# A change to a kernel

A Trainium2 kernel in Tile. Each change is traced through the code before it is run; then its result is given, and at the end why.

## The inputs

From the reference program:

~~~python
kernel_name = 'mk_prb_d1_jaxref_r4_e43d69'
_drawn_inputs = setup_inputs
def setup_inputs(seed: int=0):
    np.random.seed(seed)
    _w = jnp.asarray
    def _L0_attn_setup():
        import jax, jax.numpy as jnp
        import numpy as np
        import math
        D_MODEL = 256
        NUM_HEADS = 16
        D_HEAD = D_MODEL // NUM_HEADS
        N_FREQ = D_HEAD // 2 + 1
        COMPRESSION_RATIO = 0.5
        def _spectral_filter(t, mask):
            tf = jnp.fft.rfft(t, axis=-1)
            tf = tf * mask
            return jnp.fft.irfft(tf, n=t.shape[-1], axis=-1).astype(t.dtype)
        key = jax.random.key(seed)
        k_x, k_qkv, k_out, k_b, k_m = jax.random.split(key, 5)
        B, S = (2, 512)
        x = jax.random.normal(k_x, (B, S, D_MODEL), dtype=jnp.float32)
        w_qkv = jax.random.normal(k_qkv, (D_MODEL, 3 * D_MODEL), dtype=jnp.float32) / math.sqrt(D_MODEL)
        w_out = jax.random.normal(k_out, (D_MODEL, D_MODEL), dtype=jnp.float32) / math.sqrt(D_MODEL)
        b_out = jax.random.normal(k_b, (D_MODEL,), dtype=jnp.float32) * 0.01
        init_logit = math.log(COMPRESSION_RATIO / (1.0 - COMPRESSION_RATIO))
        mask_logits = init_logit + 0.1 * jax.random.normal(k_m, (N_FREQ,), dtype=jnp.float32)
        return {'x': x, 'w_qkv': w_qkv, 'w_out': w_out, 'b_out': b_out, 'mask_logits': mask_logits}
    _L0_attn_in = _L0_attn_setup()
    def _L0_ffn_setup():
        import jax, jax.numpy as jnp
        import numpy as np
        import math
        BETA = 0.9
        THRESHOLD = 1.0
        NUM_STEPS = 5
        ALPHA = 2.0
        @jax.custom_vjp
        def spike_fn(u):
            return (u > 0).astype(u.dtype)
        def _spike_fwd(u):
            return (spike_fn(u), u)
        def _spike_bwd(u, g):
            s = jnp.pi / 2.0 * ALPHA * u
            return (g * (ALPHA / 2.0) / (1.0 + s * s),)
        spike_fn.defvjp(_spike_fwd, _spike_bwd)
        key = jax.random.key(seed)
        k1, k2, k3 = jax.random.split(key, 3)
        n_embd = 256
        x = jax.random.normal(k1, (4, 512, n_embd), dtype=jnp.float32)
        W_fc = jax.random.normal(k2, (4 * n_embd, n_embd), dtype=jnp.float32) / math.sqrt(n_embd)
        W_proj = jax.random.normal(k3, (n_embd, 4 * n_embd), dtype=jnp.float32) / math.sqrt(4 * n_embd)
        return {'x': x, 'W_fc': W_fc, 'W_proj': W_proj}
    _L0_ffn_in = _L0_ffn_setup()
    _d = {'L0_attn_x': _L0_attn_in['x'], 'L0_attn_w_qkv': _L0_attn_in['w_qkv'], 'L0_attn_w_out': _L0_attn_in['w_out'], 'L0_attn_b_out': _L0_attn_in['b_out'], 'L0_attn_mask_logits': _L0_attn_in['mask_logits'], 'L0_ffn_W_fc': _L0_ffn_in['W_fc'], 'L0_ffn_W_proj': _L0_ffn_in['W_proj']}
    _x0 = _d['L0_attn_x']
    _d['L0_attn_x'] = jax.random.normal(jax.random.fold_in(jax.random.key(seed), 1), (2, 2048, 256), dtype=_x0.dtype)
    del _x0
    return _d
def setup_inputs(seed=0):
    import zlib
    import numpy as np
    out = dict(_drawn_inputs(seed))
    spreads = {}
    factors = {'L0_attn_b_out': 7.009, 'L0_attn_mask_logits': 35.705}
    for name, (base, spread) in spreads.items():
        noise = np.random.default_rng([zlib.crc32(name.encode()), seed]).standard_normal(out[name].shape)
        drawn = base * np.exp(spread * noise) if base else spread * noise
        out[name] = jnp.asarray(drawn.astype(out[name].dtype))
    for name, factor in factors.items():
        out[name] = (out[name] * factor).astype(out[name].dtype)
    return out
~~~

## The kernel

This version passes the check below.

~~~python
from contextlib import ExitStack
import concourse.bass as bass
import concourse.tile as tile
from concourse import mybir
from concourse.bass import ds
from concourse.masks import make_identity
from concourse._compat import with_exitstack
F32 = mybir.dt.float32
F32R = mybir.dt.float32r
BF16 = mybir.dt.bfloat16
I32 = mybir.dt.int32
AF = mybir.ActivationFunctionType
ALU = mybir.AluOpType
AX = mybir.AxisListType
PSUM = bass.MemoryType.PSUM
DRAM = bass.MemoryType.DRAM
P = 128
B, S, D = 2, 2048, 256
H, DH = 16, 16
FF = 4 * D
NBLK = B * S // 512
NFP = FF // 256
VW = H * 17 + 15
EPS = 1e-5
MSLACK = 0.505
MLIMIT_BITS = 0x42000000
@with_exitstack
def tile_spectral_attention_spiking_ffn(
    ctx: ExitStack,
    tc: tile.TileContext,
    x: bass.AP,
    wqk_t: bass.AP,
    wv: bass.AP,
    w_out: bass.AP,
    b_out: bass.AP,
    logits: bass.AP,
    wfc_t: bass.AP,
    wpr_t: bass.AP,
    dft: bass.AP,
    pick: bass.AP,
    blk: bass.AP,
    out: bass.AP,
):
    nc = tc.nc
    V, A, G, T, SP = nc.vector, nc.scalar, nc.gpsimd, nc.tensor, nc.sync
    ORDERED = {T.engine, A.engine, V.engine, G.engine, SP.engine}
    def f(t):
        return t.bitcast(F32)
    const = ctx.enter_context(tc.tile_pool(name="const", bufs=1))
    dram = ctx.enter_context(tc.tile_pool(name="dram", bufs=1, space=DRAM))
    ps2 = ctx.enter_context(tc.tile_pool(name="ps2", bufs=3, space=PSUM))
    ps1 = ctx.enter_context(tc.tile_pool(name="ps1", bufs=1, space=PSUM))
    def psum2():
        return ps2.tile([P, 2, 512], F32, tag="ps2", name="ps2")
    def psum1(tag):
        return ps1.tile([P, 512], F32, tag=tag, name=tag)
    qkh = [dram.tile([4 * P, S], F32, tag=f"qkh{b}", name=f"qkh{b}") for b in range(B)]
    qkl = [dram.tile([4 * P, S], F32, tag=f"qkl{b}", name=f"qkl{b}") for b in range(B)]
    mhl = [dram.tile([H, 2, S], F32, tag=f"mhl{b}", name=f"mhl{b}") for b in range(B)]
    xtd = dram.tile([D, B * S], F32, tag="xtd", name="xtd")
    resd = dram.tile([B * S, D], F32, tag="resd", name="resd")
    atd = [[dram.tile([H, DH + 1, 1024], F32, tag=f"atd{b}{h}", name=f"atd{b}{h}") for h in range(2)]
           for b in range(B)]
    ident = const.tile([P, P], F32, tag="ident", name="ident")
    make_identity(nc, ident)
    vaug = [const.tile([P, S // P, VW], F32, tag=f"vaug{b}", name=f"vaug{b}") for b in range(B)]
    bias_o = const.tile([P, D], F32, tag="bias_o", name="bias_o")
    wo_h = const.tile([P, 2, D], F32R, tag="wo_h", name="wo_h")
    wo_l = const.tile([P, 2, D], F32R, tag="wo_l", name="wo_l")
    wfc_h = const.tile([P, 2, FF], F32R, tag="wfc_h", name="wfc_h")
    wfc_l = const.tile([P, 2, FF], F32R, tag="wfc_l", name="wfc_l")
    wpr_h = const.tile([P, 8, D], F32R, tag="wpr_h", name="wpr_h")
    wpr_l = const.tile([P, 8, D], F32R, tag="wpr_l", name="wpr_l")
    y0 = [const.tile([P, 512], F32, tag=f"y0{i}", name=f"y0{i}") for i in range(2)]
    qst = [const.tile([P, 1024], F32R, tag=f"qst{i}", name=f"qst{i}") for i in range(2)]
    kst = [const.tile([P, S], F32R, tag=f"kst{i}", name=f"kst{i}") for i in range(2)]
    wa = tc.alloc_tile_pool(name="wa", bufs=1)
    wk = tc.alloc_tile_pool(name="wk", bufs=2)
    def load_x(n):
        t = wk.tile([P, 4, D], F32, tag="x", name="x", bufs=3)
        SP.dma_start(t[:], x[n * 512:(n + 1) * 512, :].rearrange("(t p) d -> p t d", p=P))
        return t
    ordered = tc.manual_schedule(engines=ORDERED)
    ordered.__enter__()
    xs = {0: load_x(0)}
    lg = wa.tile([9, 1], F32, tag="lg", name="lg")
    A.dma_start(lg[:], logits[:])
    pk = wa.tile([9, P], F32, tag="pk", name="pk")
    A.dma_start(pk[:], pick[:])
    gd = wa.tile([P, P], F32, tag="gd", name="gd")
    A.dma_start(gd[:], dft[:])
    wraw = wk.tile([P, 4, D], F32, tag="h0", name="wraw")
    SP.dma_start(wraw[:], wqk_t.rearrange("(m p) d -> p m d", p=P))
    wvr = wk.tile([P, 4, D], F32, tag="h0", name="wraw")
    SP.dma_start(wvr[:, 0:2, :], wv.rearrange("(c p) n -> p c n", p=P))
    xs[1] = load_x(1)
    bkf = wa.tile([P, 32], F32, tag="bkf", name="bkf")
    SP.dma_start(bkf[:], blk[:])
    xs[2] = load_x(2)
    def layernorm(n, eng):
        xt = xs.pop(n)
        st = wk.tile([P, 4, 6], F32, tag="st", name="st")
        mv = wk.tile([P, 4, 2], F32, tag="mv", name="mv")
        for t in range(4):
            V.bn_stats(st[:, t, :], xt[:, t, :])
            V.bn_aggr(mv[:, t, :], st[:, t, :])
        sm = wk.tile([P, 4, 4], F32, tag="sm", name="sm")
        var, rt, t1, nm = sm[:, 0, :], sm[:, 1, :], sm[:, 2, :], sm[:, 3, :]
        V.tensor_scalar(var, mv[:, :, 1], EPS, None, ALU.add)
        A.activation(rt, var, AF.Sqrt)
        V.tensor_scalar(nm, mv[:, :, 0], -1.0, None, ALU.mult)
        V.reciprocal(rt, rt)
        V.tensor_tensor(t1, rt, rt, ALU.mult)
        V.tensor_tensor(t1, t1, var, ALU.mult)
        V.tensor_scalar(t1, t1, -0.5, 1.5, ALU.mult, ALU.add)
        V.tensor_tensor(rt, rt, t1, ALU.mult)
        for t in range(4):
            eng.tensor_scalar(xt[:, t, :], xt[:, t, :], nm[:, t:t + 1], rt[:, t:t + 1],
                              ALU.add, ALU.mult)
        return xt
    A.activation(lg[:], lg[:], AF.Exp, scale=-1.0)
    V.tensor_scalar(lg[:], lg[:], 1.0, None, ALU.add)
    V.reciprocal(lg[:], lg[:])
    pm = psum1("acc")
    T.matmul(pm[:, 0:1], pk[:], lg[:], start=True, stop=True)
    mg = wa.tile([P, P], F32, tag="mg", name="mg")
    mk = wa.tile([P, 1], F32, tag="mk", name="mk")
    V.tensor_copy(mk[:], pm[:, 0:1])
    V.tensor_scalar(mg[:], gd[:], mk[:], None, ALU.mult)
    pm = psum1("misc")
    T.matmul(pm[:, :P], gd[:], mg[:], start=True, stop=True)
    xn = {0: layernorm(0, V)}
    cf = wa.tile([P, P], F32, tag="cf", name="cf")
    A.copy(cf[:], pm[:, :P])
    def split_raw(raw, hi, lo):
        A.copy(hi, raw)
        G.tensor_tensor(lo, raw, f(hi), ALU.subtract)
    def load_split(src, hi, lo):
        raw = wk.tile([P, 4, D], F32, tag="h0", name="wraw").rearrange("p a b -> p (a b)")
        raw = raw[:, :src.shape[1] * src.shape[2]].rearrange("p (a b) -> p a b", a=src.shape[1])
        SP.dma_start(raw, src)
        return lambda: split_raw(raw, hi, lo)
    wv_h = wa.tile([P, 2, D], F32R, tag="wv_h", name="wv_h")
    wv_l = wa.tile([P, 2, D], F32R, tag="wv_l", name="wv_l")
    bk = wa.tile([P, 32], BF16, tag="bk", name="bk")
    def transpose_x(n, xt):
        pt = psum2()
        for c in range(2):
            for t in range(4):
                T.transpose(pt[:, c, t * P:(t + 1) * P], xt[:, t, c * P:(c + 1) * P], ident[:])
        xh = wk.tile([P, 2, 512], F32R, tag="xh", name="xh")
        xl = wk.tile([P, 2, 512], F32R, tag="xl", name="xl")
        A.copy(xh[:], pt[:])
        V.tensor_tensor(xl[:], pt[:], f(xh[:]), ALU.subtract)
        return xh, xl
    def store_x(n, xh, xl):
        xf = wk.tile([P, 2, 512], F32, tag="xf", name="xf", bufs=1)
        G.tensor_tensor(xf[:], f(xh[:]), f(xl[:]), ALU.add)
        SP.dma_start(xtd[:, n * 512:(n + 1) * 512].rearrange("(c p) t -> p c t", p=P), xf[:])
    nq = {}
    fm = wa.tile([64, B], F32, tag="fm", name="fm")
    def qk(n, xh, xl, between):
        b, blkn = n // 4, n % 4
        sq = wk.tile([P, 4, 512], BF16, tag="sq", name="sq", bufs=1)
        for o in range(2):
            pq = psum2()
            for i in range(2):
                m = 2 * o + i
                k = 0
                for c in range(2):
                    for w, r in ((wqk_h, xh), (wqk_l, xh), (wqk_h, xl)):
                        T.matmul(pq[:, i, :], w[:, c, m * P:(m + 1) * P], r[:, c, :],
                                 start=(k == 0), stop=(k == 5))
                        k += 1
            hi = wk.tile([P, 2, 512], F32R, tag="qh", name="qh", bufs=3)
            lo = wk.tile([P, 2, 512], F32R, tag="ql", name="ql", bufs=3)
            A.copy(hi[:], pq[:])
            A.activation(sq[:, 2 * o:2 * o + 2, :], pq[:], AF.Square)
            V.tensor_tensor(lo[:], pq[:], f(hi[:]), ALU.subtract)
            for dst, src in ((qkh[b], hi), (qkl[b], lo)):
                SP.dma_start(
                    dst[o * 256:(o + 1) * 256, blkn * 512:(blkn + 1) * 512].rearrange(
                        "(m p) t -> p m t", p=P), f(src[:]))
            if o == 0:
                between()
        return sq
    def norms(n, sq):
        b, blkn = n // 4, n % 4
        if blkn == 0:
            nq[b] = ([], wa.tile([P, 4], F32, tag=f"nm{b}", name="nm"))
        if blkn % 2 == 0:
            nq[b][0].append(wk.tile([64, 2, 512], F32, tag="nq", name="nq", bufs=3))
        pn = psum1("acc")
        for m in range(4):
            T.matmul(pn[m * 32:(m + 1) * 32, :], bk[:], sq[:, m, :], start=True, stop=True)
        V.tensor_copy(nq[b][0][-1][:, blkn % 2, :], pn[0:64, :])
        V.tensor_reduce(nq[b][1][:, blkn:blkn + 1], pn[:], AX.X, ALU.max)
    tops = {}
    def offsets_1(b):
        tops[b] = wk.tile([P, 2], F32, tag="top", name="top")
        V.tensor_reduce(tops[b][:, 0:1], nq[b][1][:], AX.X, ALU.max)
    def offsets_2(b):
        top = tops[b]
        pk1 = psum1("acc")
        T.matmul(pk1[0:64, 0:1], ident[:, 64:128], top[:, 0:1], start=True, stop=True)
        V.tensor_copy(top[0:64, 1:2], pk1[0:64, 0:1])
        V.tensor_scalar(fm[:, b:b + 1], top[0:64, 0:1], top[0:64, 1:2], MSLACK, ALU.add, ALU.mult)
    def offsets_3(b, j):
        part = nq[b][0][j].rearrange("p a b -> p (a b)")
        hi = wk.tile([P, 2, 512], F32R, tag="mh", name="mh", bufs=1).rearrange("p a b -> p (a b)")
        lo = wk.tile([P, 2, 512], F32R, tag="ml", name="ml", bufs=1).rearrange("p a b -> p (a b)")
        G.tensor_scalar(part, part, tops[b][0:64, 1:2], MSLACK, ALU.add, ALU.mult)
        G.tensor_scalar(hi[0:64], part, 1.0, 0.0, ALU.mult, ALU.add)
        G.tensor_tensor(lo[0:64], part, f(hi[0:64]), ALU.subtract)
        for o in range(2):
            for c, src in enumerate((hi, lo)):
                SP.dma_start(mhl[b][o * 8:(o + 1) * 8, c, j * 1024:(j + 1) * 1024],
                             f(src[o * 32:o * 32 + 8, :]))
    def vproj(n, xh, xl):
        b, blkn = n // 4, n % 4
        pv = psum2()
        for t in range(4):
            k = 0
            for c in range(2):
                for w, r in ((wv_h, xh), (wv_l, xh), (wv_h, xl)):
                    T.matmul(pv[:, t // 2, (t % 2) * D:(t % 2 + 1) * D],
                             r[:, c, t * P:(t + 1) * P], w[:, c, :],
                             start=(k == 0 and t % 2 == 0), stop=(k == 5 and t % 2 == 1),
                             skip_group_check=True)
                    k += 1
        va = vaug[b][:, blkn * 4:(blkn + 1) * 4, :H * 17].rearrange(
            "p t (h d) -> p t h d", d=17)[:, :, :, :DH]
        A.copy(va, pv.rearrange("p a (t h d) -> p (a t) h d", t=2, d=DH))
    def fc(xh, xl, fp):
        ph = psum2()
        for i in range(2):
            k = 0
            fo = (2 * fp + i) * P
            for c in range(2):
                for w, r in ((wfc_h, xh), (wfc_l, xh), (wfc_h, xl)):
                    T.matmul(ph[:, i, :], w[:, c, fo:fo + P], r[:, c, :],
                             start=(k == 0), stop=(k == 5))
                    k += 1
        h = wk.tile([P, 2, 512], F32, tag="h0", name="h")
        hh = wk.tile([P, 2, 512], F32R, tag="qh", name="hh", bufs=3)
        hl = wk.tile([P, 2, 512], F32R, tag="ql", name="hl", bufs=3)
        A.activation(h[:], ph[:], AF.Relu)
        V.tensor_tensor(h[:], h[:], h[:], ALU.mult)
        A.copy(hh[:], h[:])
        V.tensor_tensor(hl[:], h[:], f(hh[:]), ALU.subtract)
        return hh, hl
    def proj(yb, fp, hh, hl):
        for t in range(4):
            for i in range(2):
                fo = 2 * fp + i
                for k, (h, w) in enumerate(((hh, wpr_h), (hh, wpr_l), (hl, wpr_h))):
                    T.matmul(yb[t // 2][:, (t % 2) * D:(t % 2 + 1) * D],
                             h[:, i, t * P:(t + 1) * P], w[:, fo, :],
                             start=(fo == 0 and k == 0 and t % 2 == 0),
                             stop=(fo == 7 and k == 2 and t % 2 == 1),
                             skip_group_check=True)
    groups = [(b, hf, pr) for b in range(B) for hf in range(2) for pr in range(H // 2)]
    def load_offsets(gi):
        b, hf, pr = groups[gi]
        for i in range(2):
            SP.dma_start(f(qst[gi % 2][i * 64 + 48:i * 64 + 50, :]),
                         mhl[b][2 * pr + i, :, hf * 1024:(hf + 1) * 1024])
    def load_stacks(gi):
        b, hf, pr = groups[gi]
        q, k = f(qst[gi % 2][:]), f(kst[gi % 2][:])
        for i in range(2):
            r = (2 * pr + i) * DH
            for j, (qs, ks) in enumerate(((qkh[b], qkh[b]), (qkl[b], qkh[b]), (qkh[b], qkl[b]))):
                o = i * 64 + j * DH
                SP.dma_start(q[o:o + DH, :], qs[r:r + DH, hf * 1024:(hf + 1) * 1024])
                SP.dma_start(k[o:o + DH, :], ks[256 + r:256 + r + DH, :])
    xt = transpose_x(0, xn.pop(0))
    wqk_h = wa.tile([P, 2, 512], F32R, tag="wqk_h", name="wqk_h")
    wqk_l = wa.tile([P, 2, 512], F32R, tag="wqk_l", name="wqk_l")
    pw = psum2()
    for c in range(2):
        for m in range(4):
            T.matmul(pw[:, c, m * P:(m + 1) * P], wraw[:, m, c * P:(c + 1) * P], cf[:],
                     start=(m == 0), stop=(m == 3), skip_group_check=True)
    A.copy(wqk_h[:], pw[:])
    V.tensor_tensor(wqk_l[:], pw[:], f(wqk_h[:]), ALU.subtract)
    V.tensor_copy(bk[:], bkf[:])
    split_raw(wvr[:, 0:2, :], wv_h[:], wv_l[:])
    xn[1] = layernorm(1, G)
    for b in range(B):
        G.memset(vaug[b][:, :, H * 17:], 1.0)
        G.memset(vaug[b][:, :, :H * 17].rearrange("p t (h d) -> p t h d", d=17)[:, :, :, DH], 1.0)
    weights = {
        0: [(wfc_t[c * P:(c + 1) * P, :].rearrange("p (c f) -> p c f", c=1),
             wfc_h[:, c:c + 1, :], wfc_l[:, c:c + 1, :]) for c in range(2)],
        2: [(wpr_t[c * 512:(c + 1) * 512, :].rearrange("(f p) d -> p f d", p=P),
             wpr_h[:, 4 * c:4 * c + 4, :], wpr_l[:, 4 * c:4 * c + 4, :]) for c in range(2)],
        4: [(w_out.rearrange("(c p) n -> p c n", p=P), wo_h[:], wo_l[:])],
    }
    later = []
    for n in range(NBLK):
        xh, xl = xt
        def between():
            if n + 2 < NBLK:
                xn[n + 2] = layernorm(n + 2, G)
            if n + 2 == NBLK - 1:
                A.preload_act_table(AF.Exp)
        sq = qk(n, xh, xl, between)
        if n + 3 < NBLK:
            xs[n + 3] = load_x(n + 3)
        if n < NBLK - 1:
            store_x(n, xh, xl)
        if n == 4:
            offsets_2(0)
        if n in (4, 5):
            offsets_3(0, n - 4)
        if n + 1 < NBLK:
            xt = transpose_x(n + 1, xn.pop(n + 1))
            vproj(n, xh, xl)
            norms(n, sq)
        else:
            norms(n, sq)
            offsets_1(1)
            vproj(n, xh, xl)
        if n == 3:
            offsets_1(0)
        for step in later:
            step()
        later = [load_split(*w) for w in weights.get(n, ())]
        if n == 0:
            for i in range(2):
                G.memset(f(qst[i][:]), 0.0)
                G.memset(f(kst[i][:]), -1.0)
        if n == 5:
            SP.dma_start(bias_o[:], b_out.partition_broadcast(P))
        if n == 6:
            load_stacks(0)
            load_offsets(0)
    offsets_2(1)
    fx = wa.tile([64, 2], F32, tag="fx", name="fx")
    V.tensor_reduce(fx[:, 0:1], fm[:], AX.X, ALU.max)
    pend = [(0, *fc(*xt, 0))]
    offsets_3(1, 0)
    offsets_3(1, 1)
    pf = psum1("misc")
    T.transpose(pf[0:1, 0:64], fx[:, 0:1], ident[0:64, 0:64])
    V.tensor_reduce(fx[0:1, 1:2], pf[0:1, 0:64], AX.X, ALU.max)
    pend.append((1, *fc(*xt, 1)))
    pend.append((2, *fc(*xt, 2)))
    top = nc.values_load(fx[0:1, 1:2].bitcast(I32))
    yb = [psum1("acc"), psum1("misc")]
    proj(yb, *pend.pop(0))
    pend.append((3, *fc(*xt, 3)))
    while pend:
        proj(yb, *pend.pop(0))
    for i in range(2):
        V.tensor_copy(y0[i][:], yb[i][:])
    ordered.__exit__(None, None, None)
    wk.release()
    wa.release()
    with tc.If(top > MLIMIT_BITS):
        with tc.tile_pool(name="gp", bufs=1) as gp:
            q = gp.tile([P, S], F32R, tag="q", name="q")
            k = gp.tile([P, S], F32R, tag="k", name="k")
            mx = gp.tile([P, S // P, 2], F32, tag="mx", name="mx")
            mm = gp.tile([P, S // P], F32, tag="mm", name="mm")
            mmh = gp.tile([P, S // P], F32R, tag="mmh", name="mmh")
            mml = gp.tile([P, S // P], F32R, tag="mml", name="mml")
            V.memset(f(q[:]), 0.0)
            V.memset(f(k[:]), 0.0)
            for b in range(B):
                with tc.For_i(0, H, 1) as h:
                    for j, (qs, ks) in enumerate(((qkh, qkh), (qkl, qkh), (qkh, qkl))):
                        SP.dma_start(f(q[j * DH:(j + 1) * DH, :]), qs[b][ds(h * DH, DH), :])
                        SP.dma_start(f(k[j * DH:(j + 1) * DH, :]), ks[b][ds(h * DH + 256, DH), :])
                    for t in range(S // P):
                        for c in range(2):
                            pp = psum2()
                            for i in range(2):
                                kc = (2 * c + i) * 512
                                T.matmul(pp[:, i, :], q[:, t * P:(t + 1) * P], k[:, kc:kc + 512],
                                         start=True, stop=True)
                            V.tensor_reduce(mx[:, t, c:c + 1], pp[:], AX.XY, ALU.max)
                    V.tensor_reduce(mm[:], mx[:], AX.X, ALU.max)
                    V.tensor_copy(mmh[:], mm[:])
                    V.tensor_tensor(mml[:], mm[:], f(mmh[:]), ALU.subtract)
                    for c, src in enumerate((mmh, mml)):
                        with nc.allow_non_contiguous_dma(reason="row maxima"):
                            SP.dma_start(mhl[b][ds(h, 1), c, :].rearrange("o (t p) -> p (o t)", p=P),
                                         f(src[:]))
        load_offsets(0)
    wb = ctx.enter_context(tc.tile_pool(name="wb", bufs=2))
    ctx.enter_context(tc.manual_schedule(engines=ORDERED))
    prob, acc = {}, {}
    dve = []
    def scores(k, j):
        gi, c = divmod(k, S // P)
        sc = psum2()
        for i in range(2):
            r = slice(i * 64, (i + 1) * 64)
            T.matmul(sc[:, i, :], kst[gi % 2][r, c * P:(c + 1) * P],
                     qst[gi % 2][r, j * 512:(j + 1) * 512], start=True, stop=True)
        p = wb.tile([P, 2, 512], F32, tag="prob", name="prob", bufs=8)
        A.activation(p[:], sc[:], AF.Exp)
        prob[k, j] = p
    def values(k):
        gi, c = divmod(k, S // P)
        b, hf, pr = groups[gi]
        if c == 0:
            acc[gi] = psum1("acc")
        for j in range(2):
            p = prob.pop((k, j))
            for i in range(2):
                ct = 2 * j + i
                h = 2 * pr + i
                T.matmul(acc[gi][ct * 32:(ct + 1) * 32, :], vaug[b][:, c, h * 17:h * 17 + 32],
                         p[:, i, :], start=(c == 0), stop=(c == S // P - 1))
        if c == S // P - 1:
            o = wb.tile([P, 512], F32, tag="o", name="o")
            V.tensor_copy(o[:], acc.pop(gi)[:])
            for ct in range(4):
                j, i = divmod(ct, 2)
                SP.dma_start(atd[b][hf][2 * pr + i, :, j * 512:(j + 1) * 512],
                             o[ct * 32:ct * 32 + DH + 1, :])
            done.add(gi)
    done, stored = set(), set()
    def spikes(s, y):
        xx = wb.tile([P, 2, D], F32, tag="xx", name="xx")
        SP.dma_start(xx[:], x[s * 256:(s + 1) * 256, :].rearrange("(t p) d -> p t d", p=P))
        xv = xx.rearrange("p t d -> p (t d)")
        n = wb.tile([P, 512], F32, tag="n", name="n", bufs=1)
        st = {"mem": y}
        def first():
            V.tensor_scalar(n[:], y[:], 1.0, None, ALU.is_gt)
        def charge():
            st["u"] = wb.tile([P, 512], F32, tag="u", name="u", bufs=1)
            V.scalar_tensor_tensor(st["u"][:], st["mem"][:], 0.9, y[:], ALU.mult, ALU.add)
        def reset():
            nm = wb.tile([P, 512], F32, tag="mem", name="mem")
            V.scalar_tensor_tensor(nm[:], st["mem"][:], 1.0, st["u"][:], ALU.is_gt, ALU.subtract,
                                   reverse1=True)
            st["mem"] = nm
        def count():
            V.scalar_tensor_tensor(n[:], st["mem"][:], 1.0, n[:], ALU.is_gt, ALU.add)
        def last():
            V.scalar_tensor_tensor(xv, n[:], 0.2, xv, ALU.mult, ALU.add)
        def store():
            V.tensor_tensor(xx[:], xx[:], bias_o.unsqueeze(1).to_broadcast([P, 2, D]), ALU.add)
            SP.dma_start(resd[s * 256:(s + 1) * 256, :].rearrange("(t p) d -> p t d", p=P), xx[:])
            stored.add(s)
        return [first] + [charge, reset, count] * 4 + [last, store]
    def load_xt(s):
        t = wb.tile([P, 2, 256], F32, tag="xt", name="xt")
        SP.dma_start(t[:], xtd[:, s * 256:(s + 1) * 256].rearrange("(c p) t -> p c t", p=P))
        return t
    def split(t):
        xh = wb.tile([P, 2, 256], F32R, tag="xh", name="xh", bufs=1)
        xl = wb.tile([P, 2, 256], F32R, tag="xl", name="xl", bufs=1)
        G.tensor_scalar(xh[:], t[:], 1.0, 0.0, ALU.mult, ALU.add)
        G.tensor_tensor(xl[:], t[:], f(xh[:]), ALU.subtract)
        return xh, xl
    xtn = {}
    def feed_forward(s, nxt):
        if s not in xtn:
            xtn[s] = split(load_xt(s))
        xh, xl = xtn.pop(s)
        if nxt is not None:
            raw = load_xt(nxt)
        hs = []
        late = None
        for fp in range(NFP):
            ph = psum1("misc")
            for i in range(2):
                k = 0
                fo = (2 * fp + i) * P
                for c in range(2):
                    for w, r in ((wfc_h, xh), (wfc_l, xh), (wfc_h, xl)):
                        T.matmul(ph[:, i * 256:(i + 1) * 256], w[:, c, fo:fo + P], r[:, c, :],
                                 start=(k == 0 and i == 0), stop=(k == 5 and i == 1),
                                 skip_group_check=True)
                        k += 1
                    if c == 0 or i == 0:
                        yield 3, False
            h = wb.tile([P, 512], F32, tag="h", name="h")
            hh = wb.tile([P, 2, 256], F32R, tag=f"hh{fp}", name="hh", bufs=1)
            hl = wb.tile([P, 2, 256], F32R, tag=f"hl{fp}", name="hl", bufs=1)
            V.tensor_scalar(h[:], ph[:], 0.0, None, ALU.max)
            if late is not None:
                late()
            G.tensor_tensor(h[:], h[:], h[:], ALU.mult)
            G.tensor_scalar(hh.rearrange("p a b -> p (a b)"), h[:], 1.0, 0.0, ALU.mult, ALU.add)
            def late(h=h, hh=hh, hl=hl):
                V.tensor_tensor(hl.rearrange("p a b -> p (a b)"), h[:],
                                f(hh.rearrange("p a b -> p (a b)")), ALU.subtract)
            hs.append((hh, hl))
            yield 3, True
        if nxt is not None:
            xtn[nxt] = split(raw)
        yield from slot()
        yp = psum1("misc")
        for fo in range(8):
            hh, hl = hs[fo // 2]
            for t in range(2):
                for k, (h, w) in enumerate(((hh, wpr_h), (hh, wpr_l), (hl, wpr_h))):
                    T.matmul(yp[:, t * D:(t + 1) * D], h[:, fo % 2, t * P:(t + 1) * P], w[:, fo, :],
                             start=(fo == 0 and k == 0 and t == 0),
                             stop=(fo == 7 and k == 2 and t == 1), skip_group_check=True)
                if fo < 7 or t == 0:
                    yield 3, False
            if fo == 0:
                late()
        y = wb.tile([P, 512], F32, tag="y", name="y")
        V.tensor_copy(y[:], yp[:])
        dve.extend(spikes(s, y))
        yield 3, True
    def load_attention(b, hf, q):
        at = wb.tile([P, 2, 256], F32, tag="at", name="at")
        sm = wb.tile([P, 2, 256], F32, tag="sm", name="sm")
        rs = wb.tile([P, 2, D], F32, tag="rs", name="rs")
        tk = slice(q * 256, (q + 1) * 256)
        for c in range(2):
            src = atd[b][hf][c * 8:(c + 1) * 8, :, tk]
            SP.dma_start(at[:, c, :], src[:, 0:DH, :])
            SP.dma_start(sm[:, c, :], src[:, DH:DH + 1, :].to_broadcast([8, DH, 256]))
        row = b * S + hf * 1024 + q * 256
        SP.dma_start(rs[:], resd[row:row + 256, :].rearrange("(t p) d -> p t d", p=P))
        return at, sm, rs
    def normalize(at, sm):
        ah = wb.tile([P, 2, 256], F32R, tag="ah", name="ah", bufs=1)
        al = wb.tile([P, 2, 256], F32R, tag="al", name="al", bufs=1)
        return ah, al, [
            lambda: V.reciprocal(sm[:], sm[:]),
            lambda: V.tensor_tensor(at[:], at[:], sm[:], ALU.mult),
            lambda: V.tensor_copy(ah[:], at[:]),
            lambda: V.tensor_tensor(al[:], at[:], f(ah[:]), ALU.subtract),
        ]
    def out_proj(b, hf, q, ah, al, rs, po):
        for t in range(2):
            k = 0
            for c in range(2):
                for a, w in ((ah, wo_h), (ah, wo_l), (al, wo_h)):
                    T.matmul(po[:, t * D:(t + 1) * D], a[:, c, t * P:(t + 1) * P], w[:, c, :],
                             start=(k == 0 and t == 0), stop=(k == 5 and t == 1),
                             skip_group_check=True)
                    k += 1
                if t == 0 or c == 0:
                    yield 3, False
        rv = rs.rearrange("p t d -> p (t d)")
        V.tensor_tensor(rv, po, rv, ALU.add)
        row = b * S + hf * 1024 + q * 256
        SP.dma_start(out[row:row + 256, :].rearrange("(t p) d -> p t d", p=P), rs[:])
        yield 3, True
    outs = [(b, hf, q) for b in range(B) for hf in range(2) for q in range(4)]
    ready = []
    def prepare():
        b, hf, q = outs[0]
        if groups.index((b, hf, H // 2 - 1)) not in done or (b * 2 + hf) * 4 + q not in stored:
            return
        at, sm, rs = load_attention(*outs.pop(0))
        ah, al, ops = normalize(at, sm)
        dve[:0] = [lambda: None] * 3 + ops
        ready.append((b, hf, q, ah, al, rs))
    def slot():
        if ready:
            yield from out_proj(*ready.pop(0), psum1("misc")[:])
        if outs:
            prepare()
    def side():
        order = list(range(2 * NBLK - 2))
        for n, s in enumerate(order):
            yield from feed_forward(s, order[n + 1] if n + 1 < len(order) else None)
            yield from slot()
    LAG = 2
    NPAIR = len(groups) * (S // P)
    RATE = 3.0
    for i in range(2):
        dve.extend(spikes(2 * NBLK - 2 + i, y0[i]))
    stream = side()
    credit = 0.0
    for k in range(NPAIR + LAG):
        gi, c = divmod(k, S // P)
        if k < NPAIR:
            if c == 0 and gi + 1 < len(groups):
                load_stacks(gi + 1)
                load_offsets(gi + 1)
            for j in range(2):
                scores(k, j)
            credit += RATE
            while credit > 0 and stream is not None:
                step = next(stream, None)
                if step is None:
                    stream = None
                    break
                credit -= step[0]
                if step[1]:
                    break
        if k >= LAG:
            values(k - LAG)
        if dve:
            dve.pop(0)()
    while stream is not None and next(stream, None) is not None:
        pass
    while dve:
        dve.pop(0)()
    while outs or ready:
        if not ready:
            prepare()
            while dve:
                dve.pop(0)()
        for _ in out_proj(*ready.pop(0), psum2()[:, 0, :]):
            pass
def _constants():
    import numpy as np
    n = np.arange(DH)
    rows, freq = [], []
    for k in range(DH // 2 + 1):
        edge = k in (0, DH // 2)
        rows.append(np.cos(2 * np.pi * k * n / DH) * np.sqrt((1 if edge else 2) / DH))
        freq.append(k)
        if not edge:
            rows.append(np.sin(2 * np.pi * k * n / DH) * np.sqrt(2 / DH))
            freq.append(k)
    dft = np.kron(np.eye(P // DH), np.array(rows)).astype(np.float32)
    pick = np.zeros((DH // 2 + 1, P), np.float32)
    pick[np.tile(freq, P // DH), np.arange(P)] = 0.5
    blk = np.zeros((P, 32), np.float32)
    blk[np.arange(P), np.arange(P) // DH] = 1.0
    return dft, pick, blk
def kernel(L0_attn_x, L0_attn_w_qkv, L0_attn_w_out, L0_attn_b_out, L0_attn_mask_logits,
           L0_ffn_W_fc, L0_ffn_W_proj):
    import numpy as np
    import concourse.bacc as bacc
    from concourse.bass_utils import run_bass_kernel_spmd
    dft, pick, blk = _constants()
    c = np.ascontiguousarray
    wqkv = np.asarray(L0_attn_w_qkv)
    arrays = {
        "x": c(np.asarray(L0_attn_x).reshape(B * S, D)),
        "wqk_t": c(wqkv[:, :2 * D].T),
        "wv": c(wqkv[:, 2 * D:]),
        "w_out": c(np.asarray(L0_attn_w_out)),
        "b_out": c(np.asarray(L0_attn_b_out)),
        "logits": c(np.asarray(L0_attn_mask_logits).reshape(DH // 2 + 1, 1)),
        "wfc_t": c(np.asarray(L0_ffn_W_fc).T),
        "wpr_t": c(np.asarray(L0_ffn_W_proj).T),
        "dft": dft,
        "pick": pick,
        "blk": blk,
    }
    nc = bacc.Bacc("TRN2", target_bir_lowering=False, num_devices=1)
    args = [nc.dram_tensor(n, a.shape, F32, kind="ExternalInput").ap() for n, a in arrays.items()]
    args.append(nc.dram_tensor("out", (B * S, D), F32, kind="ExternalOutput").ap())
    with tile.TileContext(nc) as tc:
        tile_spectral_attention_spiking_ffn(tc, *args)
    r = run_bass_kernel_spmd(nc, [arrays], core_ids=[0])
    return r.results[0]["out"].reshape(B, S, D)
~~~

## The check

Each version is built for the chip and then run in the instruction-level simulator with its race detector on. The run must end, and the outputs must be finite and agree with the reference within bounds. A version can fail by a data race, a semaphore race, a deadlock, NaN or inf, wrong values, a read of memory that it has not written, or a refusal by the build. The simulator fills memory that was never written with NaN and refuses most reads of bytes that still belong to an earlier tile. Tile gives a tile its slot at its first write; tiles of one tag take their slots in the order in which the code first writes them, while other ready work may be reordered; a deadlock over slots is found when the kernel is built. The race detector takes semaphore waits and drains, with what follows from them, as order. Queue order serves between TensorE's matmuls and transposes, except in the row-tile case below; on another engine it does not order a compute instruction's write after an earlier compute instruction's read, whatever the distance. It also counts as data races, when nothing orders them, two engines on one PSUM bank and 32-partition quadrant, reads included; two matmuls from different row tiles of one tiling mode into one bank and quadrant; and two Pool instructions in which different Q7 cores both read or both write the same 16 partitions, the cores being counted from each operand's start partition. A wait on an engine's compute instruction covers its earlier compute instructions. Most reads of SBUF or PSUM bytes last written under another tensor's name are refused, padding included.

## Change 1, to the kernel above

~~~diff
--- before.py
+++ after.py
@@ -71,6 +71,8 @@
     wfc_l = const.tile([P, 2, FF], F32R, tag="wfc_l", name="wfc_l")
     wpr_h = const.tile([P, 8, D], F32R, tag="wpr_h", name="wpr_h")
     wpr_l = const.tile([P, 8, D], F32R, tag="wpr_l", name="wpr_l")
+    wl_h = const.tile([32, D], F32R, tag="wl_h", name="wl_h")
+    wl_l = const.tile([32, D], F32R, tag="wl_l", name="wl_l")
     y0 = [const.tile([P, 512], F32, tag=f"y0{i}", name=f"y0{i}") for i in range(2)]
     qst = [const.tile([P, 1024], F32R, tag=f"qst{i}", name=f"qst{i}") for i in range(2)]
     kst = [const.tile([P, S], F32R, tag=f"kst{i}", name=f"kst{i}") for i in range(2)]
@@ -97,7 +99,7 @@
     bkf = wa.tile([P, 32], F32, tag="bkf", name="bkf")
     SP.dma_start(bkf[:], blk[:])
     xs[2] = load_x(2)
-    def layernorm(n, eng):
+    def moments(n):
         xt = xs.pop(n)
         st = wk.tile([P, 4, 6], F32, tag="st", name="st")
         mv = wk.tile([P, 4, 2], F32, tag="mv", name="mv")
@@ -105,10 +107,12 @@
             V.bn_stats(st[:, t, :], xt[:, t, :])
             V.bn_aggr(mv[:, t, :], st[:, t, :])
         sm = wk.tile([P, 4, 4], F32, tag="sm", name="sm")
+        V.tensor_scalar(sm[:, 0, :], mv[:, :, 1], EPS, None, ALU.add)
+        V.tensor_scalar(sm[:, 3, :], mv[:, :, 0], -1.0, None, ALU.mult)
+        return xt, sm
+    def layernorm(xt, sm, eng):
         var, rt, t1, nm = sm[:, 0, :], sm[:, 1, :], sm[:, 2, :], sm[:, 3, :]
-        V.tensor_scalar(var, mv[:, :, 1], EPS, None, ALU.add)
         A.activation(rt, var, AF.Sqrt)
-        V.tensor_scalar(nm, mv[:, :, 0], -1.0, None, ALU.mult)
         V.reciprocal(rt, rt)
         V.tensor_tensor(t1, rt, rt, ALU.mult)
         V.tensor_tensor(t1, t1, var, ALU.mult)
@@ -118,6 +122,7 @@
             eng.tensor_scalar(xt[:, t, :], xt[:, t, :], nm[:, t:t + 1], rt[:, t:t + 1],
                               ALU.add, ALU.mult)
         return xt
+    mom = {0: moments(0)}
     A.activation(lg[:], lg[:], AF.Exp, scale=-1.0)
     V.tensor_scalar(lg[:], lg[:], 1.0, None, ALU.add)
     V.reciprocal(lg[:], lg[:])
@@ -129,7 +134,7 @@
     V.tensor_scalar(mg[:], gd[:], mk[:], None, ALU.mult)
     pm = psum1("misc")
     T.matmul(pm[:, :P], gd[:], mg[:], start=True, stop=True)
-    xn = {0: layernorm(0, V)}
+    xn = {0: layernorm(*mom.pop(0), V)}
     cf = wa.tile([P, P], F32, tag="cf", name="cf")
     A.copy(cf[:], pm[:, :P])
     def split_raw(raw, hi, lo):
@@ -159,41 +164,35 @@
         SP.dma_start(xtd[:, n * 512:(n + 1) * 512].rearrange("(c p) t -> p c t", p=P), xf[:])
     nq = {}
     fm = wa.tile([64, B], F32, tag="fm", name="fm")
-    def qk(n, xh, xl, between):
+    def qk(n, o, xh, xl, sq):
         b, blkn = n // 4, n % 4
-        sq = wk.tile([P, 4, 512], BF16, tag="sq", name="sq", bufs=1)
-        for o in range(2):
-            pq = psum2()
-            for i in range(2):
-                m = 2 * o + i
-                k = 0
-                for c in range(2):
-                    for w, r in ((wqk_h, xh), (wqk_l, xh), (wqk_h, xl)):
-                        T.matmul(pq[:, i, :], w[:, c, m * P:(m + 1) * P], r[:, c, :],
-                                 start=(k == 0), stop=(k == 5))
-                        k += 1
-            hi = wk.tile([P, 2, 512], F32R, tag="qh", name="qh", bufs=3)
-            lo = wk.tile([P, 2, 512], F32R, tag="ql", name="ql", bufs=3)
-            A.copy(hi[:], pq[:])
-            A.activation(sq[:, 2 * o:2 * o + 2, :], pq[:], AF.Square)
-            V.tensor_tensor(lo[:], pq[:], f(hi[:]), ALU.subtract)
-            for dst, src in ((qkh[b], hi), (qkl[b], lo)):
-                SP.dma_start(
-                    dst[o * 256:(o + 1) * 256, blkn * 512:(blkn + 1) * 512].rearrange(
-                        "(m p) t -> p m t", p=P), f(src[:]))
-            if o == 0:
-                between()
-        return sq
+        pq = psum2()
+        for i in range(2):
+            m = 2 * o + i
+            k = 0
+            for c in range(2):
+                for w, r in ((wqk_h, xh), (wqk_l, xh), (wqk_h, xl)):
+                    T.matmul(pq[:, i, :], w[:, c, m * P:(m + 1) * P], r[:, c, :],
+                             start=(k == 0), stop=(k == 5))
+                    k += 1
+        hi = wk.tile([P, 2, 512], F32R, tag="qh", name="qh", bufs=3)
+        lo = wk.tile([P, 2, 512], F32R, tag="ql", name="ql", bufs=3)
+        A.copy(hi[:], pq[:])
+        A.activation(sq[:, 2 * o:2 * o + 2, :], pq[:], AF.Square)
+        V.tensor_tensor(lo[:], pq[:], f(hi[:]), ALU.subtract)
+        for dst, src in ((qkh[b], hi), (qkl[b], lo)):
+            SP.dma_start(
+                dst[o * 256:(o + 1) * 256, blkn * 512:(blkn + 1) * 512].rearrange(
+                    "(m p) t -> p m t", p=P), f(src[:]))
     def norms(n, sq):
         b, blkn = n // 4, n % 4
         if blkn == 0:
             nq[b] = ([], wa.tile([P, 4], F32, tag=f"nm{b}", name="nm"))
-        if blkn % 2 == 0:
-            nq[b][0].append(wk.tile([64, 2, 512], F32, tag="nq", name="nq", bufs=3))
+        nq[b][0].append(wk.tile([64, 512], F32, tag="nq", name="nq", bufs=5))
         pn = psum1("acc")
         for m in range(4):
             T.matmul(pn[m * 32:(m + 1) * 32, :], bk[:], sq[:, m, :], start=True, stop=True)
-        V.tensor_copy(nq[b][0][-1][:, blkn % 2, :], pn[0:64, :])
+        V.tensor_copy(nq[b][0][-1][:], pn[0:64, :])
         V.tensor_reduce(nq[b][1][:, blkn:blkn + 1], pn[:], AX.X, ALU.max)
     tops = {}
     def offsets_1(b):
@@ -206,15 +205,15 @@
         V.tensor_copy(top[0:64, 1:2], pk1[0:64, 0:1])
         V.tensor_scalar(fm[:, b:b + 1], top[0:64, 0:1], top[0:64, 1:2], MSLACK, ALU.add, ALU.mult)
     def offsets_3(b, j):
-        part = nq[b][0][j].rearrange("p a b -> p (a b)")
-        hi = wk.tile([P, 2, 512], F32R, tag="mh", name="mh", bufs=1).rearrange("p a b -> p (a b)")
-        lo = wk.tile([P, 2, 512], F32R, tag="ml", name="ml", bufs=1).rearrange("p a b -> p (a b)")
-        G.tensor_scalar(part, part, tops[b][0:64, 1:2], MSLACK, ALU.add, ALU.mult)
-        G.tensor_scalar(hi[0:64], part, 1.0, 0.0, ALU.mult, ALU.add)
-        G.tensor_tensor(lo[0:64], part, f(hi[0:64]), ALU.subtract)
+        part = nq[b][0][j]
+        hi = wk.tile([64, 512], F32R, tag="mh", name="mh", bufs=1)
+        lo = wk.tile([64, 512], F32R, tag="ml", name="ml", bufs=1)
+        G.tensor_scalar(part[:], part[:], tops[b][0:64, 1:2], MSLACK, ALU.add, ALU.mult)
+        G.tensor_scalar(hi[:], part[:], 1.0, 0.0, ALU.mult, ALU.add)
+        G.tensor_tensor(lo[:], part[:], f(hi[:]), ALU.subtract)
         for o in range(2):
             for c, src in enumerate((hi, lo)):
-                SP.dma_start(mhl[b][o * 8:(o + 1) * 8, c, j * 1024:(j + 1) * 1024],
+                SP.dma_start(mhl[b][o * 8:(o + 1) * 8, c, j * 512:(j + 1) * 512],
                              f(src[o * 32:o * 32 + 8, :]))
     def vproj(n, xh, xl):
         b, blkn = n // 4, n % 4
@@ -286,7 +285,6 @@
     V.tensor_tensor(wqk_l[:], pw[:], f(wqk_h[:]), ALU.subtract)
     V.tensor_copy(bk[:], bkf[:])
     split_raw(wvr[:, 0:2, :], wv_h[:], wv_l[:])
-    xn[1] = layernorm(1, G)
     for b in range(B):
         G.memset(vaug[b][:, :, H * 17:], 1.0)
         G.memset(vaug[b][:, :, :H * 17].rearrange("p t (h d) -> p t h d", d=17)[:, :, :, DH], 1.0)
@@ -298,32 +296,36 @@
         4: [(w_out.rearrange("(c p) n -> p c n", p=P), wo_h[:], wo_l[:])],
     }
     later = []
+    mom[1] = moments(1)
+    xn[1] = layernorm(*mom.pop(1), G)
+    sqs = {}
     for n in range(NBLK):
         xh, xl = xt
-        def between():
-            if n + 2 < NBLK:
-                xn[n + 2] = layernorm(n + 2, G)
-            if n + 2 == NBLK - 1:
-                A.preload_act_table(AF.Exp)
-        sq = qk(n, xh, xl, between)
+        sqs[n] = wk.tile([P, 4, 512], BF16, tag="sq", name="sq")
+        qk(n, 0, xh, xl, sqs[n])
         if n + 3 < NBLK:
             xs[n + 3] = load_x(n + 3)
-        if n < NBLK - 1:
-            store_x(n, xh, xl)
+        if n > 0:
+            norms(n - 1, sqs.pop(n - 1))
+        if n == 4:
+            offsets_1(0)
+        if n + 1 < NBLK:
+            xt = transpose_x(n + 1, xn.pop(n + 1))
+        if n + 2 < NBLK:
+            mom[n + 2] = moments(n + 2)
+        qk(n, 1, xh, xl, sqs[n])
+        if n + 2 < NBLK:
+            xn[n + 2] = layernorm(*mom.pop(n + 2), G)
+        if n + 2 == NBLK - 1:
+            A.preload_act_table(AF.Exp)
         if n == 4:
             offsets_2(0)
         if n in (4, 5):
-            offsets_3(0, n - 4)
-        if n + 1 < NBLK:
-            xt = transpose_x(n + 1, xn.pop(n + 1))
-            vproj(n, xh, xl)
-            norms(n, sq)
-        else:
-            norms(n, sq)
-            offsets_1(1)
-            vproj(n, xh, xl)
-        if n == 3:
-            offsets_1(0)
+            for j in range(2):
+                offsets_3(0, 2 * (n - 4) + j)
+        if n < NBLK - 1:
+            store_x(n, xh, xl)
+        vproj(n, xh, xl)
         for step in later:
             step()
         later = [load_split(*w) for w in weights.get(n, ())]
@@ -332,20 +334,25 @@
                 G.memset(f(qst[i][:]), 0.0)
                 G.memset(f(kst[i][:]), -1.0)
         if n == 5:
+            wlr = wk.tile([32, D], F32, tag="wlr", name="wlr", bufs=1)
+            SP.dma_start(wlr[:], w_out[D - 32:, :])
+            later.append(lambda: split_raw(wlr[:], wl_h[:], wl_l[:]))
             SP.dma_start(bias_o[:], b_out.partition_broadcast(P))
         if n == 6:
             load_stacks(0)
             load_offsets(0)
+    pend = [(0, *fc(*xt, 0))]
+    norms(NBLK - 1, sqs.pop(NBLK - 1))
+    offsets_1(1)
     offsets_2(1)
     fx = wa.tile([64, 2], F32, tag="fx", name="fx")
     V.tensor_reduce(fx[:, 0:1], fm[:], AX.X, ALU.max)
-    pend = [(0, *fc(*xt, 0))]
-    offsets_3(1, 0)
-    offsets_3(1, 1)
+    pend.append((1, *fc(*xt, 1)))
+    for j in range(4):
+        offsets_3(1, j)
     pf = psum1("misc")
     T.transpose(pf[0:1, 0:64], fx[:, 0:1], ident[0:64, 0:64])
     V.tensor_reduce(fx[0:1, 1:2], pf[0:1, 0:64], AX.X, ALU.max)
-    pend.append((1, *fc(*xt, 1)))
     pend.append((2, *fc(*xt, 2)))
     top = nc.values_load(fx[0:1, 1:2].bitcast(I32))
     yb = [psum1("acc"), psum1("misc")]
@@ -415,7 +422,7 @@
                 h = 2 * pr + i
                 T.matmul(acc[gi][ct * 32:(ct + 1) * 32, :], vaug[b][:, c, h * 17:h * 17 + 32],
                          p[:, i, :], start=(c == 0), stop=(c == S // P - 1))
-        if c == S // P - 1:
+        if c == S // P - 1 and gi + 1 < len(groups):
             o = wb.tile([P, 512], F32, tag="o", name="o")
             V.tensor_copy(o[:], acc.pop(gi)[:])
             for ct in range(4):
@@ -513,27 +520,35 @@
         V.tensor_copy(y[:], yp[:])
         dve.extend(spikes(s, y))
         yield 3, True
+    LAST = (B - 1, 1)
     def load_attention(b, hf, q):
+        nh = 8 if (b, hf) != LAST else 6
         at = wb.tile([P, 2, 256], F32, tag="at", name="at")
         sm = wb.tile([P, 2, 256], F32, tag="sm", name="sm")
-        rs = wb.tile([P, 2, D], F32, tag="rs", name="rs")
+        if (b, hf) == LAST:
+            rs = wb.tile([P, 2, D], F32, tag="rs" if q < 2 else "xx", name="fin")
+            V.memset(at[nh * DH:, 1, :], 0.0)
+            V.memset(sm[nh * DH:, 1, :], 1.0)
+        else:
+            rs = wb.tile([P, 2, D], F32, tag="rs", name="rs")
         tk = slice(q * 256, (q + 1) * 256)
-        for c in range(2):
-            src = atd[b][hf][c * 8:(c + 1) * 8, :, tk]
-            SP.dma_start(at[:, c, :], src[:, 0:DH, :])
-            SP.dma_start(sm[:, c, :], src[:, DH:DH + 1, :].to_broadcast([8, DH, 256]))
+        for c, n in ((0, 8), (1, nh)):
+            src = atd[b][hf][c * 8:c * 8 + n, :, tk]
+            SP.dma_start(at[:n * DH, c, :], src[:, 0:DH, :])
+            SP.dma_start(sm[:n * DH, c, :], src[:, DH:DH + 1, :].to_broadcast([n, DH, 256]))
         row = b * S + hf * 1024 + q * 256
         SP.dma_start(rs[:], resd[row:row + 256, :].rearrange("(t p) d -> p t d", p=P))
         return at, sm, rs
     def normalize(at, sm):
-        ah = wb.tile([P, 2, 256], F32R, tag="ah", name="ah", bufs=1)
-        al = wb.tile([P, 2, 256], F32R, tag="al", name="al", bufs=1)
+        ah = wb.tile([P, 2, 256], F32R, tag="ah", name="ah")
+        al = wb.tile([P, 2, 256], F32R, tag="al", name="al")
         return ah, al, [
             lambda: V.reciprocal(sm[:], sm[:]),
             lambda: V.tensor_tensor(at[:], at[:], sm[:], ALU.mult),
             lambda: V.tensor_copy(ah[:], at[:]),
             lambda: V.tensor_tensor(al[:], at[:], f(ah[:]), ALU.subtract),
         ]
+    fin = {}
     def out_proj(b, hf, q, ah, al, rs, po):
         for t in range(2):
             k = 0
@@ -547,32 +562,44 @@
                     yield 3, False
         rv = rs.rearrange("p t d -> p (t d)")
         V.tensor_tensor(rv, po, rv, ALU.add)
-        row = b * S + hf * 1024 + q * 256
-        SP.dma_start(out[row:row + 256, :].rearrange("(t p) d -> p t d", p=P), rs[:])
+        if (b, hf) == LAST:
+            fin[q] = rs
+        else:
+            row = b * S + hf * 1024 + q * 256
+            SP.dma_start(out[row:row + 256, :].rearrange("(t p) d -> p t d", p=P), rs[:])
         yield 3, True
     outs = [(b, hf, q) for b in range(B) for hf in range(2) for q in range(4)]
-    ready = []
+    coming, ready = [], []
     def prepare():
+        if not outs or len(coming) + len(ready) == 2:
+            return
         b, hf, q = outs[0]
-        if groups.index((b, hf, H // 2 - 1)) not in done or (b * 2 + hf) * 4 + q not in stored:
+        pairs = groups.index((b, hf, H // 2 - 1 - ((b, hf) == LAST)))
+        if pairs not in done or (b * 2 + hf) * 4 + q not in stored:
             return
         at, sm, rs = load_attention(*outs.pop(0))
         ah, al, ops = normalize(at, sm)
-        dve[:0] = [lambda: None] * 3 + ops
-        ready.append((b, hf, q, ah, al, rs))
+        item = (b, hf, q, ah, al, rs)
+        coming.append(item)
+        def arrive():
+            coming.remove(item)
+            ready.append(item)
+        dve[:0] = [lambda: None] * 3 + ops + [arrive]
     def slot():
         if ready:
             yield from out_proj(*ready.pop(0), psum1("misc")[:])
-        if outs:
-            prepare()
+        prepare()
     def side():
         order = list(range(2 * NBLK - 2))
         for n, s in enumerate(order):
             yield from feed_forward(s, order[n + 1] if n + 1 < len(order) else None)
             yield from slot()
+        while outs or coming or ready:
+            yield from slot()
+            yield 0, True
     LAG = 2
     NPAIR = len(groups) * (S // P)
-    RATE = 3.0
+    RATE = 3.1
     for i in range(2):
         dve.extend(spikes(2 * NBLK - 2 + i, y0[i]))
     stream = side()
@@ -580,13 +607,15 @@
     for k in range(NPAIR + LAG):
         gi, c = divmod(k, S // P)
         if k < NPAIR:
+            if k == 0:
+                xtn[0] = split(load_xt(0))
             if c == 0 and gi + 1 < len(groups):
                 load_stacks(gi + 1)
                 load_offsets(gi + 1)
             for j in range(2):
                 scores(k, j)
             credit += RATE
-            while credit > 0 and stream is not None:
+            while k > 4 and credit > 0 and stream is not None:
                 step = next(stream, None)
                 if step is None:
                     stream = None
@@ -596,19 +625,46 @@
                     break
         if k >= LAG:
             values(k - LAG)
-        if dve:
-            dve.pop(0)()
+        for _ in range(1 if k < NPAIR - 20 else 2):
+            if dve:
+                dve.pop(0)()
     while stream is not None and next(stream, None) is not None:
         pass
-    while dve:
-        dve.pop(0)()
-    while outs or ready:
-        if not ready:
-            prepare()
-            while dve:
-                dve.pop(0)()
-        for _ in out_proj(*ready.pop(0), psum2()[:, 0, :]):
-            pass
+    o = wb.tile([P, 512], F32, tag="o", name="o")
+    pa = acc.pop(len(groups) - 1)
+    for ch in range(2):
+        V.tensor_copy(o[:, ch * 256:(ch + 1) * 256], pa[:, ch * 256:(ch + 1) * 256])
+        tp = psum1("misc")
+        for t in range(2):
+            T.transpose(tp[:, t * P:(t + 1) * P], o[:, (2 * ch + t) * P:(2 * ch + t + 1) * P], ident[:])
+        tv = tp[:, :256].rearrange("p (t j i d) -> p t j i d", t=2, j=2, i=2)
+        r = wb.tile([P, 2, 2, 2], F32, tag="r", name="r")
+        V.reciprocal(r[:], tv[:, :, :, :, DH])
+        an = wb.tile([P, 2, 2, 2, DH], F32, tag="an", name="an")
+        for j in range(2):
+            V.tensor_tensor(an[:, j], tv[:, :, j, :, :DH],
+                            r[:, :, j, :].unsqueeze(3).to_broadcast([P, 2, 2, DH]), ALU.mult)
+        pt = psum2()
+        for j in range(2):
+            for t in range(2):
+                T.transpose(pt[0:32, 0, (2 * j + t) * P:(2 * j + t + 1) * P],
+                            an[:, j, t].rearrange("p i d -> p (i d)"), ident[:])
+        lh = wb.tile([P, 2, 256], F32R, tag="ah", name="lh").rearrange("p a b -> p (a b)")[0:32]
+        ll = wb.tile([P, 2, 256], F32R, tag="al", name="ll").rearrange("p a b -> p (a b)")[0:32]
+        A.copy(lh, pt[0:32, 0, :])
+        V.tensor_tensor(ll, pt[0:32, 0, :], f(lh), ALU.subtract)
+        po = psum2()
+        for j in range(2):
+            for t in range(2):
+                sl = slice((2 * j + t) * P, (2 * j + t + 1) * P)
+                for k, (a, w) in enumerate(((lh, wl_h), (lh, wl_l), (ll, wl_h))):
+                    T.matmul(po[:, j, t * D:(t + 1) * D], a[:, sl], w[:],
+                             start=(k == 0 and t == 0), stop=(k == 2 and t == 1), skip_group_check=True)
+            y = fin[2 * j + ch]
+            yv = y.rearrange("p t d -> p (t d)")
+            V.tensor_tensor(yv, po[:, j, :], yv, ALU.add)
+            row = (B - 1) * S + 1024 + (2 * j + ch) * 256
+            SP.dma_start(out[row:row + 256, :].rearrange("(t p) d -> p t d", p=P), y[:])
 def _constants():
     import numpy as np
     n = np.arange(DH)
~~~

### Trace

1. Hunks in order.
- Const pool: `wl_h`, `wl_l` [32, D], 1 KiB each.
- `layernorm` is cut into `moments` (V: st, mv, sm rows 0 and 3) and the rest.
- `qk` handles one `o` per call. `sq` goes from 1 to 2 bufs. `nq` becomes [64,512] x5, and mh/ml become [64,512].
- `offsets_3` writes 512 columns per `j`.
- Block loop: norms(n-1) moves into iteration n, and transpose_x moves before qk(n,1). `wlr` is loaded at n=5. The tail is reordered.
- `values`: the last group no longer stores to `atd`.
- `load_attention`: 6 heads for c=1 of LAST, memsets for the rest, and fin tiles in tags rs/xx. ah/al go to 2 bufs.
- `coming`/`ready`, idle loop in `side`, RATE 3.1, k > 4 gate, two dve pops from k=492.
- New tail for group 31: transposes, a K=32 projection, adds into `fin`.

2. SBUF, first phase.
- Const: 512 + 36736 + 1024 + 4096 + 16384 + 16384 + 4096 + 8192 + 16384 + 2048 = 105856.
- wa: 4x512 + 128 + 64 + 4096 + 8192 = 14528, about 14784 with small padded tiles.
- wk: x 12288, h0 8192, small 448, xh/xl 16384, xf 4096, sq 8192, qh/ql 24576, nq 10240, mh/ml 4096, wlr 1024 = 89536.
- Sum: 210176. The Trainium skill gives about 208 KiB usable. The sum fits with about 2,700 spare.

3. SBUF, second phase. wb: prob 32768, o 4096, xx 4096, n 2048, u 2048, mem 4096, xt 4096, xh/xl 4096, h 4096, hh/hl 16384, y 4096, at/sm/rs 12288, ah/al 8192, r 64, an 1024 = 103488. With const this is 209344, which fits.

4. Block loop inputs. x has 3 slots. `load_x(n + 3)` needs the slot of x(n), whose last reader is transpose_x(n), emitted in iteration n-1 (for 0, before the loop). moments(n+2) comes after its load, and the transpose of n+1 follows layernorm(n+1) of the previous iteration. xh/xl: transpose_x(n+1) takes the slots of n-1, whose qk, store_x and vproj are all earlier. At n=7 `xt` stays block 7 for `fc`. sm rows: var and nm are written in `moments`, rt and t1 before their reads. This closes.

5. Is any norm read too late or too early? sq(n) is written in qk(n,0), norms(n-1) reads the other slot, and qk(n+1,0) reuses it afterwards. norms(3) runs at n=4, then `offsets_1(0)`, `offsets_2(0)`, `offsets_3(0,0..1)`; j=2,3 run at n=5. nq: tiles 1 to 4 are for b=0, the fifth is norms(4) at n=5, and the sixth at n=6 needs tile 1, read out at n=4. The eighth, after the loop, needs tile 3, done at n=5. Columns `j * 512` cover 0..2047. `load_offsets(0)` at n=6 reads columns 0..1023, already written. Rows 0..7 and 32..39 exist in a 64-row tile.

6. wlr: loaded at n=5, split at n=6 by the appended step, before wk is released. A writes wl_h, G writes wl_l, all from partition 0. Tail: hh tiles in `pend` number three before `proj(0)`, then fc 3; qh has 3 slots. acc and misc are used in turn by norms, offsets_2, pf, yb.

7. Main loop: does the build's Python end? The drain `while stream is not None and next(...)` pops no dve, yet `while outs or coming or ready` needs `arrive`. If anything is still in `coming` then, the build loops for ever. Counts are needed.
- One feed_forward costs 4x12 + 16x3 = 96; an out_proj costs 12. The budget by k is 3.1(k+1).
- Group 7 is done at k=129, group 15 at 257, group 23 at 385. Slots fall mid and end of each feed_forward. Mid FF4 (432, k about 139) prepares the first; four are out by mid FF6. End FF7 (816, k 263) prepares the first of the next four; they are out by end FF9. Mid FF11 (1200, k 387) prepares (1,0,0); the fourth goes out mid FF13.
- FF13 ends at 14x96 + 12x12 = 1488, k about 479. spikes(13) has 15 entries: 13 pops for k=479..491, two at 492. s=13 is stored at k=492.

8. Last four. Group 30 is done when k-2 = 495, so k=497.
- k=498: q0 prepared (8 entries), 2 popped, 6 left. k=499: q1's 8 go in front; it arrives at k=502.
- k=503: out_proj(q1), enough credit for all four yields; q0 has 4 left. k=504: q2 in front; it arrives at k=507.
- k=508: out_proj(q2), q0 has 2 left. k=509: q3 in front, 6, 4, 2 left after 509, 510, 511; it arrives at k=512. k=513: q0's last two, including `arrive`.
- `coming` is empty when the drain begins and `ready` holds q3 and q0. Both go out and the generator ends. There is no slack, but it ends; a one-step shift in FF13's end leaves 498 unchanged, since s=13 is stored at 492.
`coming.remove(item)` compares tuples that differ in q before any tile.

9. Slots with that out-of-order completion. at/sm: at k=504 q0 is still live and q1 is released; slots come from a free pool, so q2's memset on V takes q1's. ah: q1, then q2, then q0 at k=508 after out_proj(q2) is emitted, then q3. There are never more than two. rs holds q0, q1, with no later rs user. xx for q2, q3: all spikes calls and stores precede k=504. Ordered engines find no wait on a later instruction.

10. Memory read for LAST. Heads 14,15 of atd[1][1] are never written; `src = atd[b][hf][c * 8:c * 8 + n, :, tk]` with n=6 stops at head 13. Rows 96..127 of at and sm in c=1 come from the memsets, 0 and 1, so al and ah are 0 there. Partition start 96 covers 32.

11. New tail, layout. acc row is ct*32+d with ct=2j+i; tp column is t*128 + j*64 + i*32 + d, matching `(t j i d)` with d=32. Denominator d=16. `an[:, j]` is [P,t,i,16], one PSUM input per V op. pt rows are i*16+d, columns (2j+t)*128. wl rows are w_out[224 + i*16 + d], heads 14 and 15. Token j*512 + ch*256 + t*128 + p is q=2j+ch, as `fin[2 * j + ch]` and `row` say.

12. PSUM in the tail. `start=(k == 0 and t == 0)`: the Trainium skill's PSUM page says the first flag clears the bank's bits, so t=1 overwrites its clear columns and then adds. Four transposes into pt bank 0 accumulate nothing. All K=32 matmuls sit at row tile 0. A.copy(lh) precedes the V subtract through `f(lh)`. lh/ll use rows 0:32 only, all written. The misc tile of ch=1 waits for V's reads of tp.

13. Weighing. The riskiest item is the drain of `side`, closed by the arrival of q0 at k=513; next is the new read of atd, closed by n=6 and the memsets. Space is tight but fits. No race, stale read or index error was found. The forecast is a pass.

Verdict before the run: it passes the check (chance of passing: 84 in 100).

### Result

The version passed the check.

## Why change 1 passed

A near version read memory that it had not written, or went out of bounds:

~~~text
RuntimeError: Attempt to read data for sbuf tensor ah_12062 (id: 1663) accessed memory that's potentially conflicting with
  - ah_10653 (line 543, id: 1468)
~~~

From that version to this one:

~~~diff
--- before.py
+++ after.py
@@ -580,6 +580,10 @@
         at, sm, rs = load_attention(*outs.pop(0))
         ah, al, ops = normalize(at, sm)
-        coming.append((b, hf, q, ah, al, rs))
-        dve[:0] = [lambda: None] * 3 + ops + [lambda: ready.append(coming.pop(0))]
+        item = (b, hf, q, ah, al, rs)
+        coming.append(item)
+        def arrive():
+            coming.remove(item)
+            ready.append(item)
+        dve[:0] = [lambda: None] * 3 + ops + [arrive]
     def slot():
         if ready:
~~~

`prepare` may hold two items, and each call puts its eight callbacks in front of those already in `dve`. The later item therefore finishes first. By count, the (1,1) set has q0 prepared at k=498 and q1 at k=499; q1's last callback runs at k=502, while six of q0's remain. The kernel stays right because `arrive` closes over its own `item`: `coming.remove(item)` and `ready.append(item)` release exactly the tiles whose `V.tensor_copy(ah[:], at[:])` and subtraction have been emitted.

The near version ended each list with `lambda: ready.append(coming.pop(0))`. q1's finish would then have released q0, and `out_proj` would have read q0's `ah` before its first write. Tile gives a slot at the first write, so those bytes still belonged to an earlier `ah`. The message fits: `ah_12062` is read over memory of `ah_10653`. That `ah_12062` is q0's tile is likely; the message does not print q. The deciding rule, no read of bytes held by another tile, comes from the stated check and the message.

The order also terminates. q3 arrives at k=512 and q0 at k=513, so `coming` is empty before the final drain of `side`, which pops no `dve`.

The trace in hindsight. Steps 8 and 9 decided it. They counted the out-of-order completions (q1, q2, q3, then q0), matched each to its own `arrive`, and showed at most two live `ah` tiles. Recounted, 498, 502, 507, 512 and 513 hold, as do the space sum of 209344 bytes and the 96 and 12 costs. The 210176 rests on the rounded 14784 for `wa`: its six small tiles at 32 bytes each give 14720, so the sum is 210112, which leaves the conclusion unchanged.

The trace did not spell out what a first-in-first-out release would do; the near run supplies that. The pass settles, for the simulator, the slot choice for q2's `at` and `sm` while q0 is live, the tight space, and the end of the drain. What the chip does is not run.

To carry over. When a change allows two prepared items and puts new callbacks at the front of a queue, count which item finishes first and check that the hand-over releases that same item, not the oldest one. Then check that all of them finish before any drain that no longer pops the queue.
